# A change to a kernel

A Trainium2 kernel in raw Bass. Each change is traced through the code before it is run; then its result is given, and at the end why.

## The inputs

The reference program's inputs, by name, type and shape:

~~~text
x: float32 [64, 32, 512]
itok_B_0_15: int32 [64]
itok_B_6_15: int32 [64]
itok_Bx16_0_63: int32 [64, 16]
itok_B_207_1644: int32 [64]
L0_cond_weights: float32 [16, 32, 32]
L1_cond_base_weight: float32 [512, 512]
L1_cond_base_bias: float32 [512]
L1_cond_lora_A_w: float32 [32, 16, 512]
L1_cond_lora_B_w: float32 [32, 512, 16]
L2_cond_Wq: float32 [4096, 512]
L2_cond_Wk: float32 [1024, 512]
L2_cond_Wv: float32 [1024, 512]
L2_cond_Wo: float32 [512, 4096]
L2_cond_q_norm_w: float32 [128]
L2_cond_k_norm_w: float32 [128]
L2_cond_k_cache: float32 [64, 32, 8, 128]
L2_cond_v_cache: float32 [64, 32, 8, 128]
L3_cond_weights: float32 [16, 32, 32]
~~~

## The kernel

This version passes the check below. Parts that the changes do not touch are left out, as marked.

~~~python
from contextlib import ExitStack
import concourse.bass as bass
import numpy as np
from concourse import mybir
F32 = mybir.dt.float32
F32R = mybir.dt.float32r
I32 = mybir.dt.int32
ALU = mybir.AluOpType
ACT = mybir.ActivationFunctionType
B, C, T = 64, 32, 512
D, HQ, HK = 128, 32, 8
REP = HQ // HK
PAGES, PSIZE, NPP = 64, 32, 16
L = NPP * PSIZE
RANK, LORAS = 16, 32
CONDS = 16
P = 128
BT = P // C
NT = B // BT
HC = T // P
KW = (NPP + 1) * PSIZE
QKB = HQ // 4 + HK // 4
VB = HK // 4
UG = BT * HK
NU = B * HK
SPLIT_AT = 5
SPLIT_LAG = 4
FIRST_AT = {8: 0, 13: 1}
LAG = 3
ROT = 24
H2 = HQ // 2
WO_AT = {UG - 2: 0, UG - 1: 2, 0: 4, 1: 6, 2: 8, 3: 11, 4: 14, 5: H2}
LOW = 11
WO_SPLIT = 8
SCALE = 1.0 / float(np.sqrt(D))
EPS = 1e-6
NEG = -1e30
TWO_PI = 2.0 * np.pi
C1 = 6.28125
C2 = float(np.float32(1.93500518798828125e-3))
C3 = float(np.float32(TWO_PI - 6.28125 - 1.93500518798828125e-3))
ROUND = 1.5 * 2.0 ** 23
PI_IN = float(np.nextafter(np.float32(np.pi), np.float32(0)))
def ge(eng, sem, val):
    if not isinstance(val, int) or val > 0:
        eng.wait_ge(sem, val)
def build(nc, x, cond_row, id_row, bt_row, idx_pages, seq_tok, seq_all, w0, w3, wb, bias,
          lora_a, lora_b, wqk, wv, wo, qn, kn, kT_cache, v_cache, ident_c, iota_c, row_c, invf_c,
          hmask_c, out):
    ctx = ExitStack()
    with ctx:
        def sb(name, shape, dt=F32):
            return ctx.enter_context(nc.sbuf_tensor(name, shape, dt))
        def rounded(name, region_at, offset, n):
            return nc.alloc_sbuf_tensor_at(name, [P, n], F32R, offset=region_at + 4 * offset)
        def sem(name):
            return ctx.enter_context(nc.semaphore(name))
        qkT_d = nc.dram_tensor("qkT_d", (B, D, QKB, P), F32, kind="Internal").ap()
        v_d = nc.dram_tensor("v_d", (REP, NT * P, VB, D), F32, kind="Internal").ap()
        oT_d = nc.dram_tensor("oT_d", (NT, D, BT, T), F32, kind="Internal").ap()
        x2_d = nc.dram_tensor("x2_d", (NT, P, T), F32, kind="Internal").ap()
        atA = -(-nc.sbuf_base // 32) * 32
        regA = sb("regA", [P, HQ * T])
        x2T_hi, x2T_lo = (rounded(f"x2T_{part}", atA, i * HC * NT * P, HC * NT * P)[:, :].rearrange("p (c n) -> p c n", c=HC)
                          for i, part in enumerate(("hi", "lo")))
        WSZ = H2 * T
        wo_hi, wo_lo = (rounded(f"wo_{part}", atA, i * WSZ, WSZ)[:, :] for i, part in enumerate(("hi", "lo")))
        wo_raw = regA[:, WSZ:2 * WSZ]
        KSZ, VSZ, OSZ = (NPP + 1) * HK * PSIZE, 4 * HK * D, VB * D
        KV = KSZ + VSZ + OSZ
        atK = -(-nc.sbuf_base // 32) * 32
        regK = sb("regK", [P, 2 * KV])
        k_sb = [regK[:, i * KV:i * KV + KSZ].rearrange("p (s h t) -> p s h t", s=NPP + 1, h=HK) for i in range(2)]
        v_sb = [regK[:, i * KV + KSZ:i * KV + KSZ + VSZ].rearrange("p (k n) -> p k n", k=4) for i in range(2)]
        vo_sb = [regK[:, i * KV + KSZ + VSZ:(i + 1) * KV] for i in range(2)]
        wo3_raw = regK[:, 0:WSZ]
        wo3_lo = rounded("wo3_lo", atK, 0, WSZ)[:, :]
        o3_raw = [regK[:, KV + i * H2 * P:KV + (i + 1) * H2 * P] for i in range(2)]
        o3_parts = [rounded(f"o3_{part}", atK, KV + (2 + i) * H2 * P, H2 * P)[:, :] for i, part in enumerate(("hi", "lo"))]
        tabs = regK[:, KV:KV + 4 * NT * D].rearrange("p (k t d) -> p k t d", k=4, t=NT)
        at = [0]
        def inK(n):
            at[0] += n
            assert at[0] <= 2 * KV
            return regK[:, at[0] - n:at[0]]
        x2_sb = [inK(T) for _ in range(4)]
        wb_lo = rounded("wb_lo", atK, at[0], HC * T)[:, :]
        wb_sb = inK(HC * T)
        x_sb = [inK(T) for _ in range(4)]
        x1_sb = [inK(T) for _ in range(4)]
        x1T_sb = [inK(T) for _ in range(4)]
        bd0 = [inK(P) for _ in range(4)]
        a4 = [inK(BT * HC * RANK).rearrange("p (c n) -> p c n", c=HC) for _ in range(4)]
        b4 = [inK(T) for _ in range(4)]
        hT = [inK(P) for _ in range(4)]
        w0_sb = inK(CONDS * C).rearrange("p (k d) -> p k d", k=CONDS)
        la_sb = inK(LORAS * HC * RANK).rearrange("p (k n) -> p k n", k=LORAS)
        CSZ = 27 * T + KW
        atC = -(-nc.sbuf_base // 32) * 32
        regC = sb("regC", [P, CSZ])
        at[0] = 0
        def inC(n):
            at[0] += n
            assert at[0] <= CSZ
            return regC[:, at[0] - n:at[0]]
        def parts(name, n):
            at[0] += n
            assert at[0] <= CSZ
            return rounded(name, atC, at[0] - n, n)[:, :]
        w_hi = [parts(f"w_hi{i}", HC * T) for i in range(2)]
        w_raw = [regC[:, at[0] + i * HC * T:at[0] + (i + 1) * HC * T] for i in range(2)]
        w_lo = [parts(f"w_lo{i}", HC * T) for i in range(2)]
        t12 = [inC(T) for _ in range(4)]
        t1_sb = [t12[i].rearrange("p (h d) -> p h d", h=4) for i in range(2)]
        t2_sb = [t12[2 + i].rearrange("p (h d) -> p h d", h=4) for i in range(2)]
        trig = [regC[:, 4 * HC * T + i * NT * (D // 2):4 * HC * T + (i + 1) * NT * (D // 2)] for i in range(2)]
        wb_hi = rounded("wb_hi", atC, 4 * HC * T, HC * T)[:, :]
        qr_sb = [inC(T) for _ in range(4)]
        x1T_hi, x1T_lo = ([rounded(f"x1T_{part}{i}", atC, at[0] - 2 * T + (2 * k + i) * T, T)[:, :] for i in range(2)]
                          for k, part in enumerate(("hi", "lo")))
        st_sb = [inC(T) for _ in range(2)]
        sq_sb = inC(T)
        qn_sb = qr_sb[0].rearrange("p (k d) -> p k d", k=4)[:, 0:2, :]
        hmask = qr_sb[0][0:BT * RANK, 2 * P:3 * P]
        invf, seqi = qr_sb[0][:, 3 * P:3 * P + D // 2], qr_sb[0][:, 3 * P + D // 2:4 * P].bitcast(I32)
        idxi = qr_sb[1][:, 0:B * 4].bitcast(I32)
        at[0] = 0
        q_sb = [inC(HK * P) for _ in range(2)]
        oT_hi = parts("oT_hi", H2 * P)
        k_hi, k_lo, q_hi, q_lo = zip(*([parts(f"{name}{i}", n) for name, n in (("k_hi", KW), ("k_lo", KW), ("q_hi", P), ("q_lo", P))]
                                       for i in range(2)))
        o_st = inC(T)
        x2r = inC(T)
        po_sb = [inC(P) for _ in range(2)]
        p_next = [inC(KW) for _ in range(3)]
        pT_sb = [inC(L) for _ in range(2)]
        pTo_sb = inC(4 * P)
        oT_lo = parts("oT_lo", H2 * P)
        at[0] = 27 * T
        p_sb = [inC(KW)] + p_next
        o3_hi, o3_lo = ((y, x) for x, y in zip((oT_hi, oT_lo), o3_parts))
        xy = [o_st, x2r]
        ones = sb("ones", [P, P])
        mask = [sb(f"mask{i}", [P, KW]) for i in range(2)]
        ident = sb("ident", [P, P])
        iota = sb("iota", [P, L])
        rowc = sb("rowc", [P, 1])
        seqt = sb("seqt", [P, NT], I32)
        pos = sb("pos", [P, NT])
        seqf = sb("seqf", [P, B])
        HD = D // 2
        ang, turns, red = (regK[:, KV + (i + 4) * NT * HD:KV + (i + 5) * NT * HD] for i in range(3))
        idx_all = sb("idx_all", [P, (B + 1) * 4], I32)
        idx = [sb(f"idx{i}", [P, 4], I32) for i in range(4)]
        cond = sb("cond", [1, B], I32)
        ids = sb("ids", [1, B], I32)
        btab = sb("btab", [1, B * NPP], I32)
        w3_sb = sb("w3_sb", [P, CONDS, C])
        bd3 = [pT_sb[i][:, 0:P] for i in range(2)]
        ss = sb("ss", [P, 4, 4])
        sd = sb("sd", [P, 4, 4])
        rstd = sb("rstd", [P, 4, 4])
        epsc = sb("epsc", [P, 1])
        nmx = sb("nmx", [P, 4])
        rs = sb("rs", [P, 4])
        rinv = sb("rinv", [P, 4])
        hold = sb("hold", [P, 4])
        S = [ctx.enter_context(nc.psum_tensor(f"S{i}", [P, 1024], F32)) for i in range(2)]
        bank4 = [ctx.enter_context(nc.psum_tensor(f"bank{i}", [P, 512], F32)) for i in range(4, 8)]
        bank = [S[0][:, 0:512], S[0][:, 512:1024], S[1][:, 0:512], S[1][:, 512:1024]] + [b[:, :] for b in bank4]
        pT, oP, yP = bank[4:6], bank[6], bank[7]
        S0 = 512 - 9 * PSIZE
        scores = [S[i][:, S0:S0 + KW] for i in range(2)]
        s_ids, s_const, s_late = sem("s_ids"), sem("s_const"), sem("s_late")
        s_w0, s_la, s_wb, s_bias = sem("s_w0"), sem("s_la"), sem("s_wb"), sem("s_bias")
        s_wbhi, s_wblo = sem("s_wbhi"), sem("s_wblo")
        s_x1hi, s_x1lo = sem("s_x1hi"), sem("s_x1lo")
        s_bin = [sem(f"s_bin{j}") for j in range(4)]
        s_xin = [sem(f"s_xin{j}") for j in range(4)]
        s_ones, s_zero, s_zero3 = sem("s_ones"), sem("s_zero"), sem("s_zero3")
        s_pick = [sem(f"s_pick{j}") for j in range(4)]
        s_pick0 = [sem(f"s_pick0{j}") for j in range(4)]
        s_mm0, s_x1, s_tx1, s_x1T = sem("s_mm0"), sem("s_x1"), sem("s_tx1"), sem("s_x1T")
        s_hmm, s_hT, s_mm1, s_x2 = sem("s_hmm"), sem("s_hT"), sem("s_mm1"), sem("s_x2")
        s_tx2, s_x2T = sem("s_tx2"), sem("s_x2T")
        s_x2st = [sem(f"s_x2st{j}") for j in range(4)]
        s_ang, s_sin, s_tab, s_dve = sem("s_ang"), sem("s_sin"), sem("s_tab"), sem("s_dve")
        s_idx0 = sem("s_idx0")
        s_w, s_whi, s_wlo = sem("s_w"), sem("s_whi"), sem("s_wlo")
        s_x2lo = sem("s_x2lo")
        s_khi, s_klo = sem("s_khi"), sem("s_klo")
        s_vp, s_vc = sem("s_vp"), sem("s_vc")
        s_vst = [sem(f"s_vst{i}") for i in range(2)]
        s_pj, s_ss, s_sd, s_rstd = sem("s_pj"), sem("s_ss"), sem("s_sd"), sem("s_rstd")
        s_rot, s_qr, s_tq, s_qT = sem("s_rot"), sem("s_qr"), sem("s_tq"), sem("s_qT")
        s_qst = [sem(f"s_qst{i}") for i in range(2)]
        s_wo_in, s_wohi, s_wolo = sem("s_wo_in"), sem("s_wohi"), sem("s_wolo")
        s_idx = sem("s_idx")
        s_k = [sem(f"s_k{i}") for i in range(2)]
        s_v = [sem(f"s_v{i}") for i in range(2)]
        s_vs = [sem(f"s_vs{i}") for i in range(2)]
        s_qhi, s_qp = sem("s_qhi"), sem("s_qp")
        s_mask, s_qk, s_mx, s_exp, s_ri, s_p = (sem(f"s_{x}") for x in ("mask", "qk", "mx", "exp", "ri", "p"))
        s_ta, s_tb, s_evA, s_evB = sem("s_ta"), sem("s_tb"), sem("s_evA"), sem("s_evB")
        s_pv, s_po = sem("s_pv"), sem("s_po")
        s_ohi, s_oev, s_ost, s_ostst = sem("s_ohi"), sem("s_oev"), sem("s_ost"), sem("s_ostst")
        s_wo, s_x2r, s_x2y, s_x2yst = sem("s_wo"), sem("s_x2r"), sem("s_x2y"), sem("s_x2yst")
        s_o3 = [sem(f"s_o3{i}") for i in range(2)]
        s_xy = [sem(f"s_xy{i}") for i in range(2)]
        s_o3hi, s_o3lo, s_wo3, s_x3 = sem("s_o3hi"), sem("s_o3lo"), sem("s_wo3"), sem("s_x3")
        s_bd3 = [sem(f"s_bd3{i}") for i in range(2)]
        s_l3, s_out, s_outst = sem("s_l3"), sem("s_out"), sem("s_outst")
        LATE = 16 * 10
        KLOAD = 16 * (NPP + 2)
        block = ctx.enter_context(nc.Block())
        def tile(i, j):
            return i + j // 4, j % 4, i * 4 + j
        def k_low(engine, b, h, u, slots):
            lo, hi = (k[u % 2].rearrange("p (s t) -> p s t", t=PSIZE)[:, slots, :] for k in (k_lo, k_hi))
            return engine.tensor_tensor(lo, k_sb[b][:, slots, h, :], hi.bitcast(F32), ALU.subtract)
        @block.sync
        def _(sp):
            SP = [mybir.EngineType.SP]
            for dst, src in ((cond[:], cond_row), (ids[:], id_row)):
                sp.dma_start(dst, src).then_inc(s_ids, 16)
            sp.dma_start(w0_sb, w0).then_inc(s_w0, 16)
            def load_x(i, j):
                i, j, t = tile(i, j)
                sp.dma_start(x_sb[j], x[bass.ds(t, 1)].rearrange("a p n -> p (a n)")).then_inc(s_xin[j], 16)
            def load_b(i, j):
                i, j, t = tile(i, j)
                _, rows = nc.values_load_multi_w_load_instructions(
                    ids[0:1, bass.ds(t * BT, BT)], engines=SP, min_val=0, max_val=LORAS - 1)
                for b in range(BT):
                    sp.dma_start(b4[j][b * RANK:(b + 1) * RANK, :],
                                 lora_b[bass.ds(rows[b], 1)].rearrange("a r n -> r (a n)")).then_inc(s_bin[j], 16)
            for j in range(2):
                load_x(0, j)
            sp.dma_start(la_sb, lora_a).then_inc(s_la, 16)
            sp.dma_start(wb_sb, wb.rearrange("p c n -> p (c n)")).then_inc(s_wb, 16)
            for j in range(4):
                sp.dma_start(b4[j][BT * RANK:BT * RANK + 1, :], bias).then_inc(s_bias, 16)
            for j in range(2, 4):
                load_x(0, j)
            sp.wait_ge(s_ids, 32)
            for j in range(4):
                load_b(0, j)
            for j in range(4):
                sp.wait_ge(s_x1, j + 1)
                load_x(1, j)
            sp.dma_start(w_raw[0], wv[0].rearrange("p c n -> p (c n)")).then_inc(s_w, 16)
            for j in range(4):
                sp.wait_ge(s_mm1, j + 1)
                load_b(1, j)
            sp.wait_ge(s_w, 16)
            sp.dma_start(w_raw[1], wv[1].rearrange("p c n -> p (c n)")).then_inc(s_w, 16)
# ... lines 257 to 274 left out
            def load_pages(b, par):
                _, pages = nc.values_load_multi_w_load_instructions(
                    btab[0:1, bass.ds(b * NPP, NPP)], engines=SP, min_val=0, max_val=PAGES - 1)
                for n in range(NPP):
                    sp.dma_start(k_sb[par][:, n, :, :].rearrange("p h t -> p (h t)"),
                                 kT_cache[bass.ds(pages[n], 1)].rearrange("a p n -> p (a n)")).then_inc(s_k[par], 16)
            def load_own(b, par):
                sp.dma_start(k_sb[par][:, NPP, :, :].rearrange("p h t -> p (h t)"),
                             qkT_d[bass.ds(b, 1), :, HK:QKB, :].rearrange("a p e n -> p (a e n)")).then_inc(s_k[par], 16)
                sp.dma_start(q_sb[par][:, :],
                             qkT_d[bass.ds(b, 1), :, 0:HK, :].rearrange("a p e n -> p (a e n)")).then_inc(s_k[par], 16)
            def load_own_v(b, par):
                for r in range(REP):
                    sp.dma_start(vo_sb[par][r * C:(r + 1) * C, :],
                                 v_d[r, bass.ds(b * C, C), :, :].rearrange("p j d -> p (j d)")).then_inc(s_vs[par], 16)
# ... lines 290 to 293 left out
            def store_qk(e, t):
                sp.wait_ge(s_qT, e * NT + t + 1)
                sp.dma_start(qkT_d[t * BT:(t + 1) * BT, :, bass.ds(e, 1), :].rearrange("b p a n -> p b (a n)"),
                             st_sb[t % 2].rearrange("p (b n) -> p b n", b=BT)).then_inc(s_qst[t % 2], 16)
# ... lines 298 to 343 left out
                        sp.dma_start(x2r, x2_d[bass.ds(g, 1)].rearrange("a p n -> p (a n)")).then_inc(s_x2r, 16)
            group(0, True, False)
            with sp.Fori(1, NT - 1) as g:
                group(g, False, False)
            group(NT - 1, False, True)
            sp.wait_ge(s_klo, NU)
            sp.wait_ge(s_qp, NU)
            sp.wait_ge(s_po, NU // 4)
            sp.wait_ge(s_ostst, 16 * 3 * BT)
            def load_o(g, i):
                sp.dma_start(o3_raw[i], oT_d[bass.ds(g, 1)].rearrange("a p b n -> p (a b n)")).then_inc(s_o3[i], 16)
            def load_xy(g, i):
                sp.dma_start(xy[i], x2_d[bass.ds(g, 1)].rearrange("a p n -> p (a n)")).then_inc(s_xy[i], 16)
            def store_out(g, i):
                sp.wait_ge(s_out, g + 1)
                sp.dma_start(out[bass.ds(g, 1)].rearrange("a p n -> p (a n)"), xy[i]).then_inc(s_outst, 16)
            for i in range(2):
                load_o(i, i)
            sp.wait_ge(s_x2y, NT)
            sp.dma_start(x2_d[NT - 1], x2r).then_inc(s_x2yst, 16)
            sp.wait_ge(s_x2yst, 16 * NT)
            for i in range(2):
                load_xy(i, i)
            sp.wait_ge(s_ostst, 16 * B)
            sp.wait_ge(s_o3lo, 1)
            load_o(2, 0)
            def turn_over(g, i, ahead):
                if ahead:
                    sp.wait_ge(s_o3lo, g + 2)
                    load_o(g + 3, 1 - i)
                store_out(g, i)
                sp.wait_ge(s_outst, g * 16 + 16)
                load_xy(g + 2, i)
            with sp.Fori(0, NT // 2 - 2) as gg:
                for i in range(2):
                    turn_over(gg * 2 + i, i, True)
            turn_over(NT - 4, 0, True)
            turn_over(NT - 3, 1, False)
            for i in range(2):
                store_out(NT - 2 + i, i)
            sp.wait_ge(s_outst, 16 * NT)
        @block.gpsimd
        def _(pool):
            PL = [mybir.EngineType.Pool]
            pool.wait_ge(s_ids, 32)
            pool.wait_ge(s_la, 16)
            def pick(i, j):
                ge(pool, s_hmm, i * 4 - 3 + j)
                _, rows = nc.values_load_multi_w_load_instructions(
                    ids[0:1, bass.ds(i * 16 + 4 * j, BT)], engines=PL, min_val=0, max_val=LORAS - 1)
                for b in range(BT):
                    nc.gpsimd.tensor_copy(a4[j][:, :, b * RANK:(b + 1) * RANK],
                                          la_sb[:, bass.ds(rows[b], 1), :].rearrange("p a (c r) -> p (a c) r", c=HC))\
                        .then_inc(s_pick[j], 1)
            for j in range(4):
                pick(0, j)
            with pool.Fori(1, NT // 4) as i:
                for j in range(4):
                    pick(i, j)
            pool.wait_ge(s_x2T, NT)
            for j in range(4):
                pool.wait_ge(s_x2st[j], 16 * (NT // 4))
            def next_idx(b, k):
                nc.gpsimd.tensor_copy(idx[k][:], idx_all[:, bass.ds(b * 4, 4)]).then_inc(s_idx, 1)
            def gather_v(k, par, m):
                nc.gpsimd.indirect_dma_start(
                    out=v_sb[par][:, m, :], out_offset=None, in_=v_cache,
                    in_offset=bass.IndirectOffsetOnAxis(ap=idx[k][:, m:m + 1], axis=0)).then_inc(s_v[par], 16)
            nc.gpsimd.memset(ones[:], 1.0).then_inc(s_ones, 1)
            pool.wait_ge(s_ones, 5)
            pool.wait_ge(s_idx0, 1)
            next_idx(0, 0)
            next_idx(1, 1)
            next_idx(2, 2)
            pool.wait_ge(s_idx, 2)
            for m in range(4):
                gather_v(0, 0, m)
            def add_halves(e, t):
                pool.wait_ge(s_rot, e * NT + t + 1)
                ge(pool, s_tq, e * NT + t - 3)
                qv = qr_sb[t % 4].rearrange("p (h d) -> p h d", h=4)
                for lo, hi in ((0, HD), (HD, 0)):
                    nc.gpsimd.tensor_tensor(qv[:, :, lo:lo + HD], t1_sb[t % 2][:, :, lo:lo + HD],
                                            t2_sb[t % 2][:, :, hi:hi + HD], ALU.add).then_inc(s_qr, 1)
            for t in range(NT):
                add_halves(0, t)
            with pool.Fori(1, QKB - 1) as e:
                for t in range(NT):
                    add_halves(e, t)
            def split_q(n, u, pair):
                b, h = u // HK % 2, u % HK
                if h == 0:
                    pool.wait_ge(s_k[b], pair * KLOAD + KLOAD)
                ge(pool, s_qk, n - 1)
                q = q_sb[b][:, h * P:(h + 1) * P]
                nc.gpsimd.tensor_tensor(q_hi[u % 2], q, ones[:], ALU.mult).then_inc(s_qhi, 1)
                pool.wait_ge(s_qhi, n + 1)
                nc.gpsimd.tensor_tensor(q_lo[u % 2], q, q_hi[u % 2].bitcast(F32), ALU.subtract)
                pool.wait_ge(s_khi, n + 1)
                k_low(nc.gpsimd, b, h, u, slice(LOW, NPP + 1)).then_inc(s_qp, 1)
            def step(g, u):
                n = g * UG + u
                fixed = isinstance(n, int)
                if not (fixed and n + 4 >= NU):
                    split_q(n + 4, u + 4, g * 2 + (u + 4) // (2 * HK))
                k, m = (u - 10) // HK, (u - 10) % HK
                if m < 4 and not (fixed and not 2 <= g * BT + k + 2 < B):
                    if m == 0:
                        b = g * BT + (k + 2)
                        pool.wait_ge(s_idx, b + 1)
                        pool.wait_ge(s_po, g * (2 * BT) + 2 * (k + 1))
                        next_idx(b + 1, (k + 3) % 4)
                    gather_v((k + 2) % 4, k % 2, m)
            for t in range(NT):
                add_halves(QKB - 1, t)
                if t == NT - 4:
                    split_q(0, 0, 0)
            split_q(1, 1, 0)
            pool.wait_ge(s_tq, QKB * NT)
            nc.gpsimd.memset(pTo_sb, 0.0).then_inc(s_ones, 1)
            for u in range(2, 4):
                split_q(u, u, 0)
            for m in range(4):
                gather_v(1, 1, m)
            for u in range(ROT):
                step(0, u)
            with pool.Fori(0, NT - 1) as g:
                for u in range(ROT, UG):
                    step(g, u)
                for u in range(ROT):
                    step(g + 1, u)
            for u in range(ROT, UG):
                step(NT - 1, u)
            pool.wait_ge(s_po, NU // 4)
            for i in range(2):
                nc.gpsimd.memset(bd3[i], 0.0).then_inc(s_zero3, 1)
        @block.scalar
        def _(act):
            def pick(dst, table, tile, done):
                _, cs = nc.values_load_multi_w_load_instructions(
                    cond[0:1, bass.ds(tile * BT, BT)], engines=[mybir.EngineType.Activation], min_val=0, max_val=CONDS - 1)
                for b in range(BT):
                    at = slice(b * C, (b + 1) * C)
                    nc.scalar.copy(dst[at, at], table[at, bass.ds(cs[b], 1), :].rearrange("p a d -> p (a d)")).then_inc(done, 1)
            def x1_turned(i, j):
                i, j, t = tile(i, j)
                act.wait_ge(s_tx1, t + 1)
                nc.scalar.copy(x1T_sb[j], bank[4]).then_inc(s_x1T, 1)
                act.wait_ge(s_x1T, t + 1)
                nc.scalar.copy(x1T_hi[j % 2], x1T_sb[j]).then_inc(s_x1hi, 1)
            def pick0(i, j):
                i, j, t = tile(i, j)
                pick(bd0[j], w0_sb, t, s_pick0[j])
            def x2_turned(i, j):
                i, j, t = tile(i, j)
                act.wait_ge(s_tx2, t + 1)
                nc.scalar.copy(x2T_hi[:, :, bass.ds(t * P, P)],
                               bank[6 + j % 2].rearrange("p (c n) -> p c n", c=HC)).then_inc(s_x2T, 1)
                act.dma_start(x2_d[bass.ds(t, 1)].rearrange("a p n -> p (a n)"), x2_sb[j]).then_inc(s_x2st[j], 16)
            def split_w(block, k, c):
                if c == 0:
                    act.wait_ge(s_w, 16 * block + 16)
                at = slice(c * T, (c + 1) * T)
                nc.scalar.copy(w_hi[k][:, at], w_raw[k][:, at]).then_inc(s_whi, 1)
            def round1a(i, first, last):
                for j in range(4):
                    if not (last and j == 3):
                        x1_turned(i, j + 1)
                    if not last:
                        pick0(i, j + 4)
                    if not (first and j == 0):
                        x2_turned(i, j - 1)
                    if last:
                        for c in range(2):
                            split_w(j // 2, j // 2, j % 2 * 2 + c)
            for dst, src in ((ident[:], ident_c), (hmask, hmask_c)):
                act.dma_start(dst, src).then_inc(s_const, 16)
            act.wait_ge(s_ids, 32)
            act.wait_ge(s_w0, 16)
            act.wait_ge(s_zero, 4)
            for j in range(4):
                pick0(0, j)
            x1_turned(0, 0)
            act.wait_ge(s_wb, 16)
            for c in range(HC):
                nc.scalar.copy(wb_hi[:, c * T:(c + 1) * T], wb_sb[:, c * T:(c + 1) * T]).then_inc(s_wbhi, 1)
            round1a(0, True, False)
            with act.Fori(1, NT // 4 - 1) as i:
                round1a(i, False, False)
            round1a(NT // 4 - 1, False, True)
            x2_turned(NT // 4 - 1, 3)
            for j in range(VB):
                for t in range(NT):
                    u = j * NT + t
                    act.wait_ge(s_vp, u + 1)
                    ge(act, s_vst[t % 2], 16 * (u // 2))
                    nc.scalar.copy(st_sb[t % 2], bank[t % 4]).then_inc(s_vc, 1)
                    if j == 1 and 0 <= t - SPLIT_AT < HC:
                        split_w(VB, 0, t - SPLIT_AT)
                if j == 0:
                    for k in range(2):
                        act.wait_ge(s_ang, k + 1)
                        nc.scalar.activation(trig[k], trig[k], ACT.Sin).then_inc(s_sin, 1)
            def squares(e, t):
                act.wait_ge(s_pj, e * NT + t + 1)
                for h in range(4):
                    last = nc.scalar.activation(sq_sb[:, h * D:(h + 1) * D], bank[t % 4][:, h * D:(h + 1) * D], ACT.Square,
                                                accum_out=ss[:, t % 4, h:h + 1])
                last.then_inc(s_ss, 1)
                act.wait_ge(s_ss, e * NT + t + 1)
                nc.scalar.activation(sd[:, t % 4, :], ss[:, t % 4, :], ACT.Sqrt, bias=epsc[:], scale=1.0 / D).then_inc(s_sd, 1)
            def evac(e, t):
                act.wait_ge(s_tq, e * NT + t + 1)
                ge(act, s_qst[t % 2], e * 128 + 16 * (t // 2))
                nc.scalar.copy(st_sb[t % 2].rearrange("p (b h s) -> p h b s", b=BT, h=4),
                               bank[4 + t % 2].rearrange("p (h b s) -> p h b s", h=4, b=BT)).then_inc(s_qT, 1)
            def ahead(e, t):
                return (e, t + LAG) if t + LAG < NT else (e + 1, t + LAG - NT)
            for j in range(2):
                act.wait_ge(s_vst[j], 16 * VB * NT // 2)
            act.wait_ge(s_tab, 1)
            for t in range(LAG):
                squares(0, t)
            def block_qk(e, k):
                for t in range(NT):
                    squares(*ahead(e, t))
                    evac(e, t)
                    if 0 <= t - SPLIT_AT < HC:
                        split_w(e + (VB + 1), 1 - k, t - SPLIT_AT)
            block_qk(0, 0)
            with act.Fori(0, QKB // 2 - 1) as ee:
                block_qk(ee * 2 + 1, 1)
                block_qk(ee * 2 + 2, 0)
            def split_k(n, u, pair):
                b, h = u // HK % 2, u % HK
                if h == 0:
                    act.wait_ge(s_k[b], pair * KLOAD + KLOAD)
                ge(act, s_qk, n - 1)
                nc.scalar.copy(k_hi[u % 2].rearrange("p (s t) -> p s t", t=PSIZE), k_sb[b][:, :, h, :]).then_inc(s_khi, 1)
            def exps(n, u):
                act.wait_ge(s_mx, n + 1)
                p = p_sb[u % 4]
                nc.scalar.activation(p, p, ACT.Exp, bias=nmx[:, u % 4:u % 4 + 1],
                                     scale=-1.0, accum_out=rs[:, u % 4:u % 4 + 1]).then_inc(s_exp, 1)
            def out_heads(g, u):
                q = (u - 4) // 4
                act.wait_ge(s_po, g * HK + (q + 1))
                if q % 2 == 0:
                    if q == 0:
                        ge(act, s_wo, g)
                    b = q // 2
                    nc.scalar.copy(oT_hi.rearrange("p (r n) -> p r n", n=P)[:, :, b * C:(b + 1) * C],
                                   oP.rearrange("p (r s) -> p r s", s=C)).then_inc(s_ohi, 1)
                else:
                    ge(act, s_ostst, g * (16 * BT) + 16 * (q // 2))
                    nc.scalar.copy(o_st, oP).then_inc(s_ost, 1)
            def split_wo(half, h, raw):
                if h == 0:
                    act.wait_ge(s_wo_in, 16 * half + 16)
                at = slice(h * T, (h + 1) * T)
                nc.scalar.copy(wo_hi[:, at], raw[:, at]).then_inc(s_wohi, 1)
            def step(g, u):
                n = g * UG + u
                fixed = isinstance(n, int)
                if not (fixed and n + 4 >= NU):
                    split_k(n + 4, u + 4, g * 2 + (u + 4) // (2 * HK))
                if u % 4 == 0:
                    if not (fixed and n + 2 >= NU):
                        exps(n + 2, u + 2)
                    if not (fixed and n == 0):
                        out_heads(g, u)
                act.wait_ge(s_ta, n + 1)
                ge(act, s_pv, n - 1)
                nc.scalar.copy(pT_sb[u % 2], pT[u % 2]).then_inc(s_evA, 1)
                if u % 4 == 3:
                    act.wait_ge(s_tb, g * HK + (u // 4 + 1))
                    ge(act, s_po, g * HK + u // 4)
                    for r in range(4):
                        rows = slice(r * C, (r + 1) * C)
                        last = nc.scalar.copy(pTo_sb[rows, r * P:(r + 1) * P], pT[0][rows, 0:P])
                    last.then_inc(s_evB, 1)
                if u % 4 and not (fixed and n + 2 >= NU):
                    exps(n + 2, u + 2)
            for t in range(NT):
                if t + LAG < NT:
                    squares(QKB - 1, t + LAG)
                if t in FIRST_AT:
                    split_k(FIRST_AT[t], FIRST_AT[t], 0)
                evac(QKB - 1, t)
            for u in range(2):
                exps(u, u)
                split_k(u + 2, u + 2, 0)
            act.wait_ge(s_ones, 6)
            for u in range(ROT):
                step(0, u)
                if 0 <= u - WO_SPLIT < H2:
                    split_wo(0, u - WO_SPLIT, wo_raw)
            with act.Fori(0, NT - 1) as g:
                for u in range(ROT, UG):
                    step(g, u)
                for u in range(ROT):
                    step(g + 1, u)
            for u in range(ROT, UG):
                step(NT - 1, u)
            out_heads(NT - 1, UG)
            def high(g, i):
                act.wait_ge(s_o3[i], (g - i) * 8 + 16)
                ge(act, s_wo3, g - 1)
                nc.scalar.copy(o3_hi[i].rearrange("p (r b s) -> p b r s", b=BT, s=C),
                               o3_raw[i].rearrange("p (b r s) -> p b r s", b=BT, s=C)).then_inc(s_o3hi, 1)
                ge(act, s_l3, g - 1)
                pick(bd3[i], w3_sb, g, s_bd3[i])
            act.wait_ge(s_late, LATE)
            act.wait_ge(s_zero3, 2)
            high(0, 0)
            act.wait_ge(s_wo, NT)
            for h in range(H2):
                split_wo(1, h, wo3_raw)
            high(1, 1)
            with act.Fori(1, NT // 2) as gg:
                for i in range(2):
                    high(gg * 2 + i, i)
        @block.vector
        def _(dve):
            chain = [0]
            def link(ins):
                chain[0] += 1
                ins.then_inc(s_dve, 1)
                dve.wait_ge(s_dve, chain[0])
            def add0(i, j):
                i, j, t = tile(i, j)
                dve.wait_ge(s_mm0, t + 1)
                nc.vector.tensor_tensor(x1_sb[j], bank[j % 2], x_sb[j], ALU.add).then_inc(s_x1, 1)
            def x1_low(i, j):
                i, j, t = tile(i, j)
                dve.wait_ge(s_x1hi, t + 1)
                nc.vector.tensor_tensor(x1T_lo[j % 2], x1T_sb[j], x1T_hi[j % 2].bitcast(F32), ALU.subtract).then_inc(s_x1lo, 1)
            def own_rank(i, j):
                i, j, t = tile(i, j)
                dve.wait_ge(s_hmm, t + 1)
                nc.vector.tensor_tensor(hT[j][0:BT * RANK, :], bank[5][0:BT * RANK, 0:P], hmask, ALU.mult).then_inc(s_hT, 1)
            def add1(i, j):
                i, j, t = tile(i, j)
                dve.wait_ge(s_mm1, t + 1)
                ge(dve, s_x2st[j], i * 16)
                nc.vector.tensor_tensor(x2_sb[j], bank[2 + j % 2], x1_sb[j], ALU.add).then_inc(s_x2, 1)
            def x2_low(i, j):
                i, j, t = tile(i, j)
                at = bass.ds(t * P, P)
                dve.wait_ge(s_x2T, t + 1)
                nc.vector.tensor_tensor(x2T_lo[:, :, at], bank[6 + j % 2].rearrange("p (c n) -> p c n", c=HC),
                                        x2T_hi[:, :, at].bitcast(F32), ALU.subtract).then_inc(s_x2lo, 1)
            def split_w(block, k, c):
                dve.wait_ge(s_whi, block * HC + (c + 1))
                at = slice(c * T, (c + 1) * T)
                nc.vector.tensor_tensor(w_lo[k][:, at], w_raw[k][:, at], w_hi[k][:, at].bitcast(F32), ALU.subtract)\
                    .then_inc(s_wlo, 1)
            for j in range(4):
                nc.vector.memset(bd0[j], 0.0).then_inc(s_zero, 1)
                nc.vector.memset(hT[j][BT * RANK:BT * RANK + 1, :], 1.0).then_inc(s_ones, 1)
            def round1a(i, first, last):
                for j in range(4):
                    if not (last and j >= 2):
                        add0(i, j + 2)
                    own_rank(i, j)
                    if not (last and j == 3):
                        x1_low(i, j + 1)
                    if not (first and j == 0):
                        x2_low(i, j - 1)
                    if last:
                        for c in range(2):
                            split_w(j // 2, j // 2, j % 2 * 2 + c)
                    add1(i, j)
            for j in range(2):
                add0(0, j)
            x1_low(0, 0)
            for c in range(HC):
                dve.wait_ge(s_wbhi, c + 1)
                at = slice(c * T, (c + 1) * T)
                nc.vector.tensor_tensor(wb_lo[:, at], wb_sb[:, at], wb_hi[:, at].bitcast(F32), ALU.subtract).then_inc(s_wblo, 1)
            dve.wait_ge(s_const, 32)
            round1a(0, True, False)
            with dve.Fori(1, NT // 4 - 1) as i:
                round1a(i, False, False)
            round1a(NT // 4 - 1, False, True)
            x2_low(NT // 4 - 1, 3)
            dve.wait_ge(s_late, LATE)
            link(nc.vector.tensor_copy(pos[:], seqt[:]))
            link(nc.vector.tensor_scalar(pos[:], pos[:], rowc[:], None, ALU.add))
            a3 = ang.rearrange("p (t f) -> p t f", t=NT)
            link(nc.vector.tensor_tensor(a3, pos[:, :].unsqueeze(2).to_broadcast([P, NT, HD]),
                                         invf[:, :].unsqueeze(1).to_broadcast([P, NT, HD]), ALU.mult))
            for k, turn in ((0, 0.0), (1, 0.25)):
                link(nc.vector.tensor_scalar(red, ang, 1.0 / TWO_PI, turn, ALU.mult, ALU.add))
                link(nc.vector.tensor_scalar(turns, red, ROUND, None, ALU.add))
                link(nc.vector.tensor_scalar(turns, turns, ROUND, None, ALU.subtract))
                link(nc.vector.scalar_tensor_tensor(out=red, in0=turns, scalar=-C1, in1=ang, op0=ALU.mult, op1=ALU.add))
                link(nc.vector.scalar_tensor_tensor(out=red, in0=turns, scalar=-C2, in1=red, op0=ALU.mult, op1=ALU.add))
                link(nc.vector.scalar_tensor_tensor(out=red, in0=turns, scalar=-C3, in1=red, op0=ALU.mult, op1=ALU.add))
                link(nc.vector.tensor_scalar(red, red, turn * TWO_PI, PI_IN, ALU.add, ALU.min))
                nc.vector.tensor_scalar(trig[k], red, -PI_IN, None, ALU.max).then_inc(s_ang, 1)
                dve.wait_ge(s_ang, k + 1)
            for c in range(HC):
                split_w(VB, 0, c)
            for i in range(2):
                nc.vector.memset(mask[i][:, L:KW], 0.0)
            nc.vector.tensor_copy(seqf[:], seqi)
            nc.vector.memset(idx_all[:, B * 4:], 0.0)
            nc.vector.tensor_scalar(idx_all[:, 0:B * 4], idxi, float(PSIZE), rowc[:], ALU.mult, ALU.add).then_inc(s_idx0, 1)
            dve.wait_ge(s_sin, 2)
# ... lines 754 to 762 left out
            def rotate(e, t, k):
                n = e * NT + t
                dve.wait_ge(s_sd, n + 1)
                nc.vector.reciprocal(rstd[:, t % 4, :], sd[:, t % 4, :]).then_inc(s_rstd, 1)
                ge(dve, s_qr, n * 2 - 2)
                dve.wait_ge(s_rstd, n + 1)
                for m, dst in ((0, t1_sb), (1, t2_sb)):
                    for h in range(4):
                        last = nc.vector.scalar_tensor_tensor(
                            out=dst[t % 2][:, h, :], in0=bank[t % 4][:, h * D:(h + 1) * D], scalar=rstd[:, t % 4, h:h + 1],
                            in1=tabs[:, 2 * k + m, t, :], op0=ALU.mult, op1=ALU.mult)
                last.then_inc(s_rot, 1)
            def block_qk(e, buf, table):
                for t in range(NT):
                    rotate(e, t, table)
                    if buf is None and t == NT - 4:
                        make_mask(0, 0)
                        split_k(0, 0)
                    if 0 <= t - SPLIT_AT - SPLIT_LAG < HC and buf is not None:
                        split_w(e + (VB + 1), 1 - buf, t - SPLIT_AT - SPLIT_LAG)
            def make_mask(b, par):
                nc.vector.tensor_scalar(mask[par][:, 0:L], iota[:], seqf[:, bass.ds(b, 1)], NEG, ALU.is_ge, ALU.mult)\
                    .then_inc(s_mask, 1)
            def split_k(n, u):
                b, h = u // HK % 2, u % HK
                dve.wait_ge(s_khi, n + 1)
                k_low(nc.vector, b, h, u, slice(0, LOW)).then_inc(s_klo, 1)
            def masked_max(n, u, b):
                if u % HK == 0:
                    dve.wait_ge(s_mask, b + 1)
                dve.wait_ge(s_qk, n + 1)
                nc.vector.memset(hold[:, u % 4:u % 4 + 1], 0.0)
                nc.vector.tensor_tensor_reduce(
                    out=p_sb[u % 4], in0=scores[u % 2], in1=mask[u // HK % 2][:], scale=-SCALE, scalar=3e38,
                    op0=ALU.add, op1=ALU.min, accum_out=nmx[:, u % 4:u % 4 + 1]).then_inc(s_mx, 1)
            def inverse(n, u):
                dve.wait_ge(s_exp, n + 1)
                nc.vector.reciprocal(rinv[:, u % 4:u % 4 + 1], rs[:, u % 4:u % 4 + 1]).then_inc(s_ri, 1)
            def normalise(n, u):
                dve.wait_ge(s_ri, n + 1)
                p, j = p_sb[u % 4], u % 4
                nc.vector.tensor_scalar(po_sb[u // 4 % 2][:, j * C:(j + 1) * C], p[:, L:KW], rinv[:, j:j + 1], None, ALU.mult)
                nc.vector.tensor_scalar(p[:, 0:L], p[:, 0:L], rinv[:, j:j + 1], None, ALU.mult).then_inc(s_p, 1)
            def out_low(g, b):
                dve.wait_ge(s_ohi, g * BT + (b + 1))
                at = slice(b * C, (b + 1) * C)
                nc.vector.tensor_tensor(oT_lo.rearrange("p (r n) -> p r n", n=P)[:, :, at], oP.rearrange("p (r s) -> p r s", s=C),
                                        oT_hi.rearrange("p (r n) -> p r n", n=P)[:, :, at].bitcast(F32), ALU.subtract)\
                    .then_inc(s_oev, 1)
            def residual(g):
                dve.wait_ge(s_wo, g + 1)
                dve.wait_ge(s_x2r, g * 16 + 16)
                nc.vector.tensor_tensor(x2r, yP, x2r, ALU.add).then_inc(s_x2y, 1)
            def split_wo(half, h, lo, raw):
                dve.wait_ge(s_wohi, half * H2 + h + 1)
                at = slice(h * T, (h + 1) * T)
                nc.vector.tensor_tensor(lo[:, at], raw[:, at], wo_hi[:, at].bitcast(F32), ALU.subtract).then_inc(s_wolo, 1)
            def step(g, u, before):
                n = g * UG + u
                fixed = isinstance(n, int)
                if u % HK == 3 and not (fixed and n + HK >= NU):
                    make_mask(g * BT + (u // HK + 1), (u // HK + 1) % 2)
                if not (fixed and n + 1 >= NU):
                    inverse(n + 1, u + 1)
                if not (fixed and n + 2 >= NU):
                    masked_max(n + 2, u + 2, g * BT + (u + 2) // HK)
                if not (fixed and n + 1 >= NU):
                    normalise(n + 1, u + 1)
                if not (fixed and n + 4 >= NU):
                    split_k(n + 4, u + 4)
                if u % HK == 4:
                    out_low(g, u // HK)
                if before is not None and u == 6:
                    residual(before)
# ... lines 837 to 842 left out
            block_qk(HK + 1, None, 1)
            split_k(1, 1)
            for u in range(2):
                masked_max(u, u, 0)
                split_k(u + 2, u + 2)
            inverse(0, 0)
            normalise(0, 0)
# ... lines 850 to 863 left out
            def low(g, i):
                dve.wait_ge(s_o3hi, g + 1)
                nc.vector.tensor_tensor(o3_lo[i].rearrange("p (r b s) -> p b r s", b=BT, s=C),
                                        o3_raw[i].rearrange("p (b r s) -> p b r s", b=BT, s=C),
                                        o3_hi[i].rearrange("p (r b s) -> p b r s", b=BT, s=C).bitcast(F32), ALU.subtract)\
                    .then_inc(s_o3lo, 1)
            def residual3(g, i):
                dve.wait_ge(s_wo3, g + 1)
                dve.wait_ge(s_xy[i], (g - i) * 8 + 16)
                nc.vector.tensor_tensor(xy[i], bank[i], xy[i], ALU.add).then_inc(s_x3, 1)
            def finish(g, i):
                dve.wait_ge(s_l3, g + 1)
                nc.vector.tensor_tensor(xy[i], bank[2 + i], xy[i], ALU.add).then_inc(s_out, 1)
# ... lines 877 to 891 left out
        def _(pe):
            def transposes(dst, src):
                for c in range(4):
                    last = nc.tensor.transpose(dst[:, c * P:(c + 1) * P], src[:, c * P:(c + 1) * P], ident[:])
                return last
            def mix0(i, j):
                i, j, t = tile(i, j)
                pe.wait_ge(s_pick0[j], i * 4 + 4)
                pe.wait_ge(s_xin[j], i * 16 + 16)
                ge(pe, s_x1, t - 1)
                nc.tensor.matmul(bank[j % 2], bd0[j], x_sb[j], start=True, stop=True).then_inc(s_mm0, 1)
            def turn1(i, j):
                i, j, t = tile(i, j)
                pe.wait_ge(s_x1, t + 1)
                ge(pe, s_x1T, t)
                transposes(bank[4], x1_sb[j]).then_inc(s_tx1, 1)
# ... lines 908 to 921 left out
            def own_adapters(i, j):
                i, j, t = tile(i, j)
                pe.wait_ge(s_hT, t + 1)
                pe.wait_ge(s_bin[j], i * 64 + 64)
                nc.tensor.matmul(bank[2 + j % 2], hT[j][0:BT * RANK + 1, :], b4[j][0:BT * RANK + 1, :], start=False, stop=True)\
                    .then_inc(s_mm1, 1)
            def turn2(i, j):
                i, j, t = tile(i, j)
                pe.wait_ge(s_x2, t + 1)
                ge(pe, s_x2lo, t - 1)
                transposes(bank[6 + j % 2], x2_sb[j]).then_inc(s_tx2, 1)
            def round1a(i, first, last):
                for j in range(4):
                    if not (last and j >= 2):
                        mix0(i, j + 2)
                    if not (last and j == 3):
                        turn1(i, j + 1)
                    base(i, j)
                    if not (first and j == 0):
                        turn2(i, j - 1)
                    own_adapters(i, j)
            pe.wait_ge(s_ones, 4)
            mix0(0, 0)
            mix0(0, 1)
# ... lines 946 to 954 left out
            def project(t, k):
                for c in range(HC):
                    rows, cols = slice(t * P, (t + 1) * P), slice(c * T, (c + 1) * T)
                    for m, (a, w) in enumerate(((x2T_hi, w_hi), (x2T_hi, w_lo), (x2T_lo, w_hi))):
                        last = nc.tensor.matmul(bank[t % 4], a[:, c, rows], w[k][:, cols],
                                                start=(c == 0 and m == 0), stop=(c == HC - 1 and m == 2))
                return last
# ... lines 962 to 968 left out
            def project_qk(e, t, k):
                if t == 0:
                    pe.wait_ge(s_wlo, e * HC + (VB + 1) * HC)
                ge(pe, s_rot, e * NT + t - 3)
                project(t, k).then_inc(s_pj, 1)
            def turn_qk(e, t):
                pe.wait_ge(s_qr, e * (2 * NT) + 2 * t + 2)
                ge(pe, s_qT, e * NT + t - 1)
                transposes(bank[4 + t % 2], qr_sb[t % 4]).then_inc(s_tq, 1)
            def block_qk(e, k, last):
                for t in range(NT):
                    if t + LAG < NT:
                        project_qk(e, t + LAG, k)
                    elif not last:
                        project_qk(e + 1, t + LAG - NT, 1 - k)
                    turn_qk(e, t)
                    if last and t == NT - LAG:
                        score(0, 0)
            def score(n, u):
                pe.wait_ge(s_klo, n + 1)
                pe.wait_ge(s_qp, n + 1)
                ge(pe, s_mx, n - 1)
                halves = (slice(0, 9 * PSIZE), slice(9 * PSIZE, KW))
                for m, (q, k) in enumerate(((q_hi, k_hi), (q_hi, k_lo), (q_lo, k_hi))):
                    for at in halves:
                        last = nc.tensor.matmul(scores[u % 2][:, at], q[u % 2], k[u % 2][:, at],
                                                start=(m == 0), stop=(m == 2))
                last.then_inc(s_qk, 1)
            def turn_p(g, u):
                n = g * UG + u
                pe.wait_ge(s_p, n + 1)
                ge(pe, s_evA, n - 1)
                transposes(pT[u % 2], p_sb[u % 4]).then_inc(s_ta, 1)
                if u % 4 == 3:
                    pe.wait_ge(s_evA, n)
                    nc.tensor.transpose(pT[0][:, 0:P], po_sb[u // 4 % 2], ident[:]).then_inc(s_tb, 1)
# ... lines 1005 to 1025 left out
            def split_product(dst, o, w, h, first, last):
                rows, cols = slice(h * P, (h + 1) * P), slice(h * T, (h + 1) * T)
                for m, (a, c) in enumerate(((0, 0), (0, 1), (1, 0))):
                    done = nc.tensor.matmul(dst, o[a][:, rows], w[c][:, cols], start=(first and m == 0), stop=(last and m == 2))
                return done
            def out_proj(g, h0, h1):
                if h0 == 0:
                    pe.wait_ge(s_oev, g * BT + BT)
                    pe.wait_ge(s_wolo, H2)
                for h in range(h0, h1):
                    last = split_product(yP, (oT_hi, oT_lo), (wo_hi, wo_lo), h, h == 0, h == H2 - 1)
                if h1 == H2:
                    last.then_inc(s_wo, 1)
            def step(g, u, before):
                n = g * UG + u
                fixed = isinstance(n, int)
                if not (fixed and n + 2 >= NU):
                    score(n + 2, u + 2)
                if u % 4:
                    turn_p(g, u)
                of = g if u >= UG - 2 else before
                if u in WO_AT and WO_AT[u] < H2 and of is not None:
                    out_proj(of, WO_AT[u], WO_AT[(u + 1) % UG])
                if u > 0:
                    values(g, u - 1)
                elif not (fixed and n == 0):
                    values(g - 1, UG - 1)
                if u % 4 == 0:
                    turn_p(g, u)
# ... lines 1055 to 1075 left out
            def out_proj3(g, i, first):
                pe.wait_ge(s_o3lo, g + 1)
                ge(pe, s_x3, g - 1)
                for h in range(H2):
                    if first:
                        pe.wait_ge(s_wolo, H2 + h + 1)
                    last = split_product(bank[i], (o3_hi[i], o3_lo[i]), (wo_hi, wo3_lo), h, h == 0, h == H2 - 1)
                last.then_inc(s_wo3, 1)
            def mix3(g, i):
                pe.wait_ge(s_x3, g + 1)
                pe.wait_ge(s_bd3[i], (g - i) * 2 + BT)
                nc.tensor.matmul(bank[2 + i], bd3[i], xy[i], start=True, stop=True).then_inc(s_l3, 1)
# ... lines 1088 to 1095 left out
def kernel(x, itok_B_0_15, itok_B_6_15, itok_Bx16_0_63, itok_B_207_1644, L0_cond_weights, L1_cond_base_weight,
# ... lines 1097 to 1100 left out
    def blocks(w, n):
        return np.asarray(w).reshape(n, T, HC, P).transpose(0, 3, 2, 1)
# ... lines 1103 to 1106 left out
    arrays = {
# ... lines 1108 to 1114 left out
        "w0": np.tile(np.asarray(L0_cond_weights).transpose(1, 0, 2), (BT, 1, 1)),
        "w3": np.tile(np.asarray(L3_cond_weights).transpose(1, 0, 2), (BT, 1, 1)),
# ... lines 1117 to 1128 left out
        "iota_c": np.tile(np.arange(L, dtype=np.float32), (P, 1)),
        "row_c": (np.arange(P) % C).astype(np.float32).reshape(P, 1),
        "invf_c": np.tile((1.0 / 10000.0 ** (np.arange(0, D, 2) / D)).astype(np.float32), (P, 1)),
# ... lines 1132 to 1135 left out
    aps = {k: nc.dram_tensor(k, v.shape, mybir.dt.from_np(v.dtype), kind="ExternalInput").ap() for k, v in arrays.items()}
    aps["out"] = nc.dram_tensor("out", (NT, P, T), F32, kind="ExternalOutput").ap()
# ... lines 1138 to 1141 left out
~~~

## The check

Each version is built for the chip and then run in the instruction-level simulator with its race detector on. The run must end, and the outputs must be finite and agree with the reference within bounds. A version can fail by a data race, a semaphore race, a deadlock, NaN or inf, wrong values, a read of memory that it has not written, or a refusal by the build. The simulator fills memory that was never written with NaN and refuses most reads of bytes that still belong to an earlier tile.

## Change 1, to the kernel above

~~~diff
--- before.py
+++ after.py
@@ -95,7 +95,7 @@
         hT = [inK(P) for _ in range(4)]
         w0_sb = inK(CONDS * C).rearrange("p (k d) -> p k d", k=CONDS)
         la_sb = inK(LORAS * HC * RANK).rearrange("p (k n) -> p k n", k=LORAS)
-        CSZ = 27 * T + KW
+        CSZ = 27 * T + KW + 2 * P
         atC = -(-nc.sbuf_base // 32) * 32
         regC = sb("regC", [P, CSZ])
         at[0] = 0
@@ -127,8 +127,8 @@
         at[0] = 0
         q_sb = [inC(HK * P) for _ in range(2)]
         oT_hi = parts("oT_hi", H2 * P)
-        k_hi, k_lo, q_hi, q_lo = zip(*([parts(f"{name}{i}", n) for name, n in (("k_hi", KW), ("k_lo", KW), ("q_hi", P), ("q_lo", P))]
-                                       for i in range(2)))
+        k_hi, k_lo = zip(*([parts(f"{name}{i}", KW) for name in ("k_hi", "k_lo")] for i in range(2)))
+        q_hi, q_lo = [parts("q_hi0", P)], [parts("q_lo0", P)]
         o_st = inC(T)
         x2r = inC(T)
         po_sb = [inC(P) for _ in range(2)]
@@ -138,6 +138,8 @@
         oT_lo = parts("oT_lo", H2 * P)
         at[0] = 27 * T
         p_sb = [inC(KW)] + p_next
+        q_hi.append(parts("q_hi1", P))
+        q_lo.append(parts("q_lo1", P))
         o3_hi, o3_lo = ((y, x) for x, y in zip((oT_hi, oT_lo), o3_parts))
         xy = [o_st, x2r]
         ones = sb("ones", [P, P])
@@ -456,17 +458,17 @@
                     gather_v((k + 2) % 4, k % 2, m)
             for t in range(NT):
                 add_halves(QKB - 1, t)
-                if t == NT - 4:
-                    split_q(0, 0, 0)
-            split_q(1, 1, 0)
+                if t in (NT - 4, NT - 2):
+                    u = (t - (NT - 4)) // 2
+                    split_q(u, u, 0)
+            for u in range(2, 4):
+                split_q(u, u, 0)
             pool.wait_ge(s_tq, QKB * NT)
             nc.gpsimd.memset(pTo_sb, 0.0).then_inc(s_ones, 1)
-            for u in range(2, 4):
-                split_q(u, u, 0)
-            for m in range(4):
-                gather_v(1, 1, m)
             for u in range(ROT):
                 step(0, u)
+                if 2 <= u < 6:
+                    gather_v(1, 1, u - 2)
             with pool.Fori(0, NT - 1) as g:
                 for u in range(ROT, UG):
                     step(g, u)
@@ -629,12 +631,15 @@
                     squares(QKB - 1, t + LAG)
                 if t in FIRST_AT:
                     split_k(FIRST_AT[t], FIRST_AT[t], 0)
+                if t == NT - 1:
+                    exps(0, 0)
+                    split_k(2, 2, 0)
                 evac(QKB - 1, t)
-            for u in range(2):
-                exps(u, u)
-                split_k(u + 2, u + 2, 0)
-            act.wait_ge(s_ones, 6)
+            exps(1, 1)
+            split_k(3, 3, 0)
             for u in range(ROT):
+                if u == 3:
+                    act.wait_ge(s_ones, 6)
                 step(0, u)
                 if 0 <= u - WO_SPLIT < H2:
                     split_wo(0, u - WO_SPLIT, wo_raw)
~~~

### Trace

1. Hunks in order.
- `CSZ` grows by `2 * P`: regC, 256 floats (1024 bytes) per partition.
- The `k_hi, k_lo, q_hi, q_lo` packing is replaced: both K pairs come first, then `q_hi0`, `q_lo0`. Every later buffer up to `oT_lo` shifts.
- `q_hi1`, `q_lo1` are appended after `p_sb[0]`, past `27 * T`.
- Pool: `split_q(1)` moves from after the last `add_halves` to t = 14; `split_q(2)`, `split_q(3)` move ahead of the `s_tq` wait and the `pTo_sb` memset; `gather_v(1, 1, m)` moves into steps 2 to 5 (`s_v[1]`).
- Activation: `exps(0, 0)` and `split_k(2, 2, 0)` move before `evac(QKB - 1, 15)`; the `s_ones` 6 wait moves to u = 3.

2. Space. Floats: regA 16384, regK 2 × 8704 = 17408, regC 13824 + 544 + 256 = 14624. Bytes: 65536 + 69632 + 58496 = 193664. The rest: ones 512, masks 4352, ident 512, iota 2048, btab 4096, w3_sb 2048, idx_all 1040, and 1224 in small tensors, giving 15832. The sum is 209496, plus under 300 for rounding to 32 bytes. The Trainium skill's SBUF page gives about 208 KiB usable, 212992 bytes. It fits, and `q_lo1` ends exactly at 14624 = `CSZ`.

3. New addresses in regC, in floats. `q_sb` 0–2048, `oT_hi` 2048–4096, `k_hi0` 4096–4640, `k_lo0` 4640–5184, `k_hi1` 5184–5728, `k_lo1` 5728–6272, `q_hi0` 6272–6400, `q_lo0` 6400–6528, `o_st` 6528–7040, `x2r` 7040–7552, `po_sb` 7552–7808, `p_next` 7808–9440, `pT_sb` 9440–10464, `pTo_sb` 10464–10976, `oT_lo` 10976–13024, `p_sb[0]` 13824–14368, `q_hi1` 14368–14496, `q_lo1` 14496–14624.
Projection phase under the same bytes: `w_hi` 0–4096, `w_lo[0]` 4096–6144, `w_lo[1]` 6144–8192 (in place over `w_raw`), t1/t2 8192–10240, `qr_sb` 10240–12288, `st_sb` 12288–13312, `sq_sb` 13312–13824.
Formerly `q_hi0`, `q_lo0` lay at 5184–5440, inside `w_lo[0]`. Now they lie inside `w_lo[1]`.

4. Which weight buffer does the last block, e = 9, read? Activation runs `block_qk(0, 0)`, then `block_qk(ee * 2 + 1, 1)` and `block_qk(ee * 2 + 2, 0)` for ee = 0..3, so e = 8 has k = 0 and calls `split_w(e + (VB + 1), 1 - k, ...)`, filling buffer 1 with block 11, which is e = 9. In `project`, the m = 1 matmul for c = 0 reads `w_lo[1][:, 0:512]`, addresses 6144–6656, for every t from 0 to 15. Thus `w_lo[0]` is free during e = 9, but 6272–6528 stays live until `project(15, 1)` ends.

5. When does Pool write `q_hi0`? At t = 12, after `add_halves(9, 12)`, it runs `split_q(0, 0, 0)`. Its waits before `tensor_tensor(q_hi[u % 2], q, ones[:], ALU.mult)` are:
- `s_rot` ≥ 9·16 + 13 = 157;
- `s_tq` ≥ 9·16 + 9 = 153, the turn of t = 8;
- `s_k[0]` ≥ `KLOAD`;
- `ge(pool, s_qk, -1)`, which emits nothing.
The `s_khi` wait follows both q writes.

6. Do these waits reach the end of the projection? `s_rot` 157 comes from `rotate(9, 12)`, which waits `s_sd` 157, from `squares(9, 12)`, which waits `s_pj` 157: `project(9, 12)` is done. `rotate(9, 12)` also waits `s_qr` ≥ 2·156 − 2 = 310, the sums of t = 10, which shows nothing later about TensorE. `s_tq` 153 places TensorE past the turn of t = 8, hence past `project(9, 11)`.
Can `s_k[0]` imply more? Its SP issue lines are partly left out. However, `split_k(0, 0, 0)` waits on the same `KLOAD` at Activation's t = 8, before `evac(9, 8)`. The count must therefore be reachable with evacuations only through t = 7; waiting for more would stop the passing code. The turn of t = 7 has only `project(9, 10)` before it. So `s_k[0]` cannot require projects 13 to 15.

7. Where is TensorE then? `block_qk` runs `project_qk(9, t + 3)` and then `turn_qk(9, t)`. `project(9, 15)` sits after `turn_qk(9, 11)`, which needs the sums of t = 11, and itself waits `s_rot` ≥ 156. Pool needs only two more small adds (t = 12) before it writes `q_hi0`. No semaphore chain orders `project(9, 13)`, `(9, 14)` or `(9, 15)` before that write. The reads of 6144–6656 and the writes of 6272–6400 and 6400–6528 touch the same bytes in all partitions. This is an unordered write against reads, and it can also corrupt the final K/V column block.

8. Is `split_q(1)` at t = 14 racing as well? `q_hi1` and `q_lo1` are outside every projection buffer. Pool's part of `k_lo1` (slots 11–16) is 6080–6272, reaching into `w_lo[1]`. It waits `s_khi` ≥ 2, from `split_k(1)` at Activation's t = 13, issued after `squares(9, 15)` at t = 12 passed `s_pj` 160. So project 15 is finished, and this one is ordered. DVE's part is 5728–6080, inside `w_lo[0]`.

9. Deadlock check. Pool at t = 14 needs `s_khi` 2; Activation gets there after `evac(9, 12)`, which needs the sums of t = 12, already issued. Pool's `split_q(2)` needs `s_qk` 1 and `s_khi` 3. `score(0, 0)` runs after TensorE's turn 13; `exps(0, 0)` needs `s_mx` 1, which DVE gives after rotate 15 and `split_k(1, 1)`; `split_k(2)` then follows, and `evac(9, 15)` after it waits only on the turn of t = 15, which needs evac 13. `split_q(3)` needs score 1, which depends on `s_qp` 2 and `s_klo` 2. No cycle appears in the printed lines.

10. Remaining moves. The `s_ones` 6 wait stands before the first `pTo_sb` write at u = 3. The `pTo_sb` memset still follows `s_tq` 160, so `qr_sb` is free. `gather_v(1, 1, ...)` also follows that wait, which covers the `tabs` overlap, and precedes the u = 18 reuse of slot 1. `p_sb[0]` is outside `sq_sb`, so the early `exps(0, 0)` is safe.

11. Weighing. Space and liveness close. The new home of `q_hi0` and `q_lo0` is met first: Pool writes them while TensorE may still read `w_lo[1]` for t = 13 to 15, with no ordering in any printed wait. The missing order holds on every schedule, while wrong values depend on timing, so the race should be reported first.

Verdict before the run: it fails with a data race (chance of passing: 5 in 100).

### Result

The version failed with a data race.

~~~text
RaceCondition: Single-core race (core 0)
WRITE(q_hi0_71) without proper synchronization with prior op READ(w_lo1_60) which is PE instruction #3334, but this WRITE is only synchronized with PE instructions through #3296.
Prior Instruction I-13940 :  PE Matmult out=[dt.float32@S1_set+512:[[1024, 128], [1, 512]]] in=[dt.float32r@w_lo1_60_set:[[2048, 128], [1, 512]], dt.float32r@x2T_hi_49_set+1920:[[8192, 128], [1, 128]]] start_tensor_calc=False stop_tensor_calc=False tile_size=(128, 128) tile_position=(0, 0) 
Current Instruction I-5309 :  PL TensorTensor wait:S[s_k0]>=288 out=[dt.float32r@q_hi0_71_set:[[128, 128], [1, 128]]] in=[dt.float32@regC_set:[[14624, 128], [1, 128]], dt.float32@ones_set:[[128, 128], [1, 128]]] op=AluOpType.mult  update:S[s_qhi]++1
~~~

## Trying a fix

Steps 4 to 7 found this. The WRITE is `split_q(0)`'s multiply into `q_hi0`; the READ, PE #3334, is `project`'s Matmult on `w_lo1`, while Pool is synchronized only through #3296. Keeping the q pair for u = 0 inside `w_lo[0]` cures it without delaying Pool; `q_lo0` moves along.

~~~diff
--- before.py
+++ after.py
@@ -128,6 +128,8 @@
         q_sb = [inC(HK * P) for _ in range(2)]
         oT_hi = parts("oT_hi", H2 * P)
-        k_hi, k_lo = zip(*([parts(f"{name}{i}", KW) for name in ("k_hi", "k_lo")] for i in range(2)))
+        k_hi, k_lo = [parts("k_hi0", KW)], [parts("k_lo0", KW)]
         q_hi, q_lo = [parts("q_hi0", P)], [parts("q_lo0", P)]
+        k_hi.append(parts("k_hi1", KW))
+        k_lo.append(parts("k_lo1", KW))
         o_st = inC(T)
         x2r = inC(T)
~~~

`q_hi0` and `q_lo0` return to 5184–5440, inside the idle `w_lo[0]`. `k_lo1` returns to 5984–6528 and reaches `w_lo[1]`, but both of its writers wait for `s_khi` 2, behind `s_pj` 160. The total stays 14624 and `o_st` stays at 6528. Bank 4 is evacuated before the early `exps(0, 0)`, and bank 5 before `exps(1, 1)`. The remaining risk is a left-out wait that conflicts with the moved gathers or exponentials; it looks small. Chance of passing: 85 in 100.

The patched version passed the check.

The run confirms that the race is gone and that no second fault shows in the simulator; the patched version was not run on a chip. The patch cures the fault: `q_hi0` and `q_lo0` again lie in bytes that block e = 9 does not read, with no wait added. It gives up only the change's grouping of both K pairs ahead of the q pair; the moved calls all stay.

## Why change 1 failed

The rule comes from the code and the message: a reused buffer needs its last reader ordered before the new write. The passing kernel had the same early `split_q(0, 0, 0)`; what protected it was the address in `w_lo[0]`, dead during e = 9. The Trainium skill's architecture page calls unsynchronised concurrent access a real hazard, so a chip could project wrong K values, depending on timing (not run).

The trace in hindsight. The verdict was right. Steps 4 to 7 decided it: e = 9 reads buffer 1, and Pool's waits stop at `project(9, 12)`.

Step 9 says `evac(9, 15)` "waits only on the turn of t = 15"; it also has `ge(act, s_qst[t % 2], e * 128 + 16 * (t // 2))`, here 1264.

Step 7 names the "final K/V column block"; e = 9 holds K only, since `load_own` takes `HK:QKB` as K.

Step 6 reasoned around left-out SP lines for `s_k[0]`, and its argument excludes only projects 14 and 15: with evacuations through t = 7, TensorE can still finish the turn of t = 9 and `project(9, 13)`, since the turn of t = 10 is the first to need evac 8. Its conclusion holds all the same: the message shows that the write waits for 288 and is still not ordered after the last reads, which settles that doubt.

The patched version bears out the space and deadlock conclusions. Step 8's ordering of `k_lo1` still serves there, though DVE's part, now 5984–6336, crosses into `w_lo[1]` at 6144.

To carry over. When buffers in an overlaid region are repacked, recompute each new address against the earlier phase's buffers, and check that every early writer's waits reach the last reader of the bytes it now covers.
